# A change to a kernel

A Trainium2 kernel in raw Bass for eight cores. Each change is traced through the code before it is run; then its result is given, and at the end why.

## The inputs

From the reference program:

~~~python
kernel_name = 'mk_seq_preln_d1_jaxref_4096_ecf172'
def setup_inputs(seed: int = 0):
    np.random.seed(seed)
    _w = jnp.asarray
    def _L0_attn_setup():
        import jax, jax.numpy as jnp
        import numpy as np
        B, S, D_IN = (2, 2048, 4096)
        D_OUT, N_HEADS, N_KV = (4096, 32, 8)
        HEAD_DIM = D_OUT // N_HEADS
        GROUP = N_HEADS // N_KV
        CTX = 4096
        ROPE_BASE = 10000.0
        def precompute_rope(head_dim, theta_base, context_length):
            inv_freq = 1.0 / theta_base ** (jnp.arange(0, head_dim, 2, dtype=jnp.float32) / head_dim)
            pos = jnp.arange(context_length, dtype=jnp.float32)
            angles = pos[:, None] * inv_freq[None, :]
            angles = jnp.concatenate([angles, angles], axis=1)
            return (jnp.cos(angles), jnp.sin(angles))
        def compute_rope(x, cos, sin):
            s, hd = (x.shape[2], x.shape[3])
            x1, x2 = (x[..., :hd // 2], x[..., hd // 2:])
            rotated = jnp.concatenate([-x2, x1], axis=-1)
            c = cos[:s][None, None]
            si = sin[:s][None, None]
            return x * c + rotated * si
        key = jax.random.key(seed)
        kx, kq, kk, kv, ko = jax.random.split(key, 5)
        scale = 0.02
        x = jax.random.normal(kx, (B, S, D_IN), dtype=jnp.float32)
        Wq = jax.random.normal(kq, (D_IN, D_OUT), dtype=jnp.float32) * scale
        Wk = jax.random.normal(kk, (D_IN, N_KV * HEAD_DIM), dtype=jnp.float32) * scale
        Wv = jax.random.normal(kv, (D_IN, N_KV * HEAD_DIM), dtype=jnp.float32) * scale
        Wo = jax.random.normal(ko, (D_OUT, D_OUT), dtype=jnp.float32) * scale
        cos, sin = precompute_rope(HEAD_DIM, ROPE_BASE, CTX)
        return {'x': x, 'Wq': Wq, 'Wk': Wk, 'Wv': Wv, 'Wo': Wo, 'cos': cos, 'sin': sin}
    _L0_attn_in = _L0_attn_setup()
    def _L0_ffn_setup():
        import jax, jax.numpy as jnp
        import numpy as np
        key = jax.random.key(seed)
        k = jax.random.split(key, 6)
        x = jax.random.normal(k[0], (4, 2048, 4096), jnp.float32)
        W = jax.random.normal(k[1], (4096, 4096), jnp.float32) * 0.02
        bias = jax.random.normal(k[2], (4096,), jnp.float32) * 0.02
        A = jax.random.normal(k[3], (16, 16, 4096), jnp.float32) * 0.02
        Bf = jax.random.normal(k[4], (16, 4096, 16), jnp.float32) * 0.02
        coeffs = jax.random.uniform(k[5], (16,), jnp.float32)
        scales = jnp.full((16,), 0.5, jnp.float32)
        return {'x': x, 'W': W, 'bias': bias, 'A': A, 'Bf': Bf, 'coeffs': coeffs, 'scales': scales}
    _L0_ffn_in = _L0_ffn_setup()
    _d = {
        "L0_attn_x": _L0_attn_in["x"],
        "L0_attn_Wq": _L0_attn_in["Wq"],
        "L0_attn_Wk": _L0_attn_in["Wk"],
        "L0_attn_Wv": _L0_attn_in["Wv"],
        "L0_attn_Wo": _L0_attn_in["Wo"],
        "L0_attn_cos": _L0_attn_in["cos"],
        "L0_attn_sin": _L0_attn_in["sin"],
        "L0_ffn_W": _L0_ffn_in["W"],
        "L0_ffn_bias": _L0_ffn_in["bias"],
        "L0_ffn_A": _L0_ffn_in["A"],
        "L0_ffn_Bf": _L0_ffn_in["Bf"],
        "L0_ffn_coeffs": _L0_ffn_in["coeffs"],
        "L0_ffn_scales": _L0_ffn_in["scales"],
    }
    _x0 = _d["L0_attn_x"]
    _d["L0_attn_x"] = jax.random.normal(jax.random.fold_in(jax.random.key(seed), 1), (8, 2048, 4096), dtype=_x0.dtype)
    del _x0
    return _d
~~~

## The kernel

This version passes the check below. Parts that the changes do not touch are left out, as marked.

~~~python
import math
from contextlib import ExitStack
import numpy as np
import ml_dtypes
import concourse.bass as bass
import concourse.mybir as mybir
from concourse.bass_utils import run_bass_kernel_spmd
F32 = mybir.dt.float32
BF16 = mybir.dt.bfloat16
AF = mybir.ActivationFunctionType
ALU = mybir.AluOpType
AX = mybir.AxisListType
S = 2048
D = 4096
HALF = 1024
NH = 32
NKV = 8
HD = 128
NKC = 32
RSQ = 1.0 / math.sqrt(HD)
EPS = 1e-5
LIFT = 35.0
TINY = 1.0e-18
WO, LORA, FFN, NT = 48, 80, 82, 114
NU = 2 * NT
SEM_NAMES = (
    "cid", "ctri", "csm", "cm", "wrow", "wx", "wxe",
    "w0", "w1", "w2", "xt0", "xt1", "xt2", "xt3", "xtb", "nr", "bs", "la", "lb", "lr", "rs", "xn", "lt", "lc",
    "cs", "sn", "ud", "pf", "t2", "qk", "sqd", "nm", "mx", "mq", "mkx", "mkr", "lk", "hk", "eb", "nb",
    "vt", "vc", "ks0", "ks1", "kl0", "kl1", "sc", "ex", "mk", "av", "da", "dn", "oc", "ln", "rb", "cx",
    "xl0", "xl1", "xl2", "xl3", "xs0", "xs1", "xb", "sw", "ax", "aq",
    "st", "smn", "sm2", "sv", "rr", "fold", "ss", "sb", "xa", "bf0", "bf1", "xf0", "xf1",
    "f2", "ot", "out0", "out1",
)
def unit_order(H):
    if H == 0:
        head = [(0, 0), (1, 0), (2, 0), (0, 1), (1, 1), (2, 1)]
    else:
        head = [(t, b) for t in range(3) for b in (0, 1)]
    return head + [(t, b) for t in range(3, NT) for b in (0, 1)]
USEQ = {(H, t, b): NU * H + i for H in (0, 1) for i, (t, b) in enumerate(unit_order(H))}
ROPE = {u: i for i, u in enumerate(u for u in USEQ if u[1] < WO and u[1] % 6 != 1)}
ROPE_UNITS = list(ROPE)
VNUM = {u: i for i, u in enumerate(u for u in USEQ if u[1] < WO and u[1] % 6 == 1)}
V_UNITS = list(VNUM)
def q_tile(h):
    return 6 * (h // 4) + 2 + h % 4
class Step:
    def __init__(self, H, h, j, pieces, diag, first, final):
        self.H, self.h, self.j = H, h, j
        self.pieces, self.diag, self.first, self.final = pieces, diag, first, final
        self.unit = 64 * H + 2 * h + j
        self.cols = max(c + 512 - q for _, c, q in pieces)
def steps_of(H, h, j):
    n = 4 * (2 * H + j)
    out = [Step(H, h, j, [(n, 0, 0), (n + 1, 512, 128)], 512, True, False),
           Step(H, h, j, [(n + 2, 0, 256), (n + 3, 256, 384)], 256, False, n == 0)]
    return out + [Step(H, h, j, [(k, 0, 0), (k + 1, 512, 0)], None, False, k == n - 2) for k in range(0, n, 2)]
STEPS = [st for H in (0, 1) for h in range(NH) for j in (0, 1) for st in steps_of(H, h, j)]
STEP_END = {}
DIAG = {}
SUMS = [0]
for _n, _st in enumerate(STEPS):
    STEP_END[_st.unit] = _n + 1
    if _st.diag:
        DIAG[_n] = len(DIAG)
    SUMS.append(SUMS[-1] + (3 if _st.diag and _st.final else 2))
def dense_order(H):
    out = []
    for t, b in unit_order(H):
        if t != WO:
            out += [(t, b, kc) for kc in range(NKC)]
        elif b == 0:
            out += [(t, 0, kc) for kc in range(28)] + [(t, 1, kc) for kc in range(28)]
            out += [(t, 0, kc) for kc in range(28, 32)] + [(t, 1, kc) for kc in range(28, 32)]
    return out
def score_places(H):
    base = 0 if H == 0 else STEP_END[63]
    at = {}
    for h in range(NH):
        g, i = divmod(h, 4)
        if g < 6:
# ... lines 83 to 94 left out
class Plan:
    def __init__(self):
        self.after = ({}, {})
        self.vec, self.act, self.pool, self.sync = [], [], [], []
        self.slots = []
        self.dbank = []
        self.pend = []
        self.n = 0
        self.t = 0.0
        self.hk_at = {}
        self.half_ctx = {}
        self.av_at = 0.0
        self.wait_hk = {}
        self.ln_first()
        for H in (0, 1):
            self.half(H)
        for lst in (self.vec, self.act, self.pool, self.sync):
            lst.sort(key=lambda e: e[:2])
    def put(self, lst, t, *what):
        self.n += 1
        lst.append((t, self.n, what))
    def later(self, t, *what):
        self.n += 1
        self.pend.append((t, self.n, what))
        self.pend.sort()
    def ln_tile(self, i, t0):
        for p in range(4):
            self.put(self.vec, t0 + 1.3 * p, "lnst", i, p)
        self.put(self.act, t0 + 5.3, "lnr", i)
        if i >= 8:
            self.put(self.vec, t0 + 6.6, "lnm", i)
        for p in range(4):
            if i < 8:
                self.put(self.vec, t0 + 5.9 + 0.1 * p, "lnx", i, p)
            else:
                self.put(self.act, t0 + 7.0 + 1.2 * p, "lnx", i, p)
        self.later(t0 + 8.5 if i < 8 else t0 + 14.0, "lntr", i, 0)
        self.later(t0 + 10.2 if i < 8 else t0 + 15.2, "lntr", i, 1)
    def ln_first(self):
        for i in range(8):
            if i >= 4:
                self.put(self.sync, 9.0 * (i - 3) + 9.0, "xld", i)
            self.ln_tile(i, 9.0 * (i + 1))
        self.put(self.vec, 50.0, "sneg", 0)
        self.later(100.0, "wexp")
    def emit(self, H, pos, what):
        kind = what[0]
        self.after[H].setdefault(pos, []).append(what)
        t = self.t
        if kind == "score":
            n = what[1]
            st = STEPS[n]
            self.slots.append(what)
            self.t = t = t + 0.216 * sum(512 - q for _, _, q in st.pieces) / 512
            self.put(self.act, t + 0.3, "exp", n)
            if st.diag:
                self.put(self.pool, t + 1.6, "mask", n)
            self.put(self.vec, t + (2.6 if st.diag else 1.7), "dsum", n)
            if st.final:
                self.later(t + (5.6 if st.diag else 4.4), "den", st.unit)
            self.av_at = max(self.av_at + 0.01, t + (3.8 if st.diag else 3.0))
            self.later(self.av_at, "av", n)
        elif kind == "av":
            n = what[1]
            st = STEPS[n]
            self.t = t = t + 0.216 * sum(512 - q for _, _, q in st.pieces) / 512
            if st.final:
                self.put(self.act, t + 0.2, "ocopy", st.unit)
                self.ctx_when_both(st.unit, t + 1.0)
                h = st.h
                if h == 27 and st.j == 1:
                    for i in range(4):
                        self.put(self.sync, t + 1.0, "xl", 64 * H + i)
                if H == 1 and h % 4 == 3 and h < 24 and st.j == 1:
                    self.put(self.sync, t + 1.0, "kl", h // 4 + 2)
        elif kind == "den":
            unit = what[1]
            self.dbank.append(what)
            self.t = t = t + 0.216
            self.put(self.act, t + 0.3, "rb", unit)
            self.ctx_when_both(unit, t + 2.0)
        elif kind == "norm":
            k = what[1]
            H, tile, b = ROPE_UNITS[k]
            g, m = divmod(tile, 6)
            self.dbank.append(what)
            self.t = t = t + 0.216
            self.put(self.vec, t + 0.3, "nmax", k)
            if m == 0 and b == 1:
                self.put(self.vec, t + 0.35, "mkr", H, g)
                self.put(self.act, t + 1.5, "hk", H, g)
                self.hk_at[H, g] = t + 1.5
                for unit, g2 in self.wait_hk.pop((H, g), []):
                    self.put(self.act, t + 1.6, "eb", unit, g2)
                    self.put(self.vec, t + 2.5, "nb", unit)
            elif m >= 2:
                unit = 64 * H + 2 * (4 * g + m - 2) + b
                if (H, g) in self.hk_at:
                    t = max(t, self.hk_at[H, g])
                    self.put(self.act, t + 1.6, "eb", unit, g)
                    self.put(self.vec, t + 2.5, "nb", unit)
                else:
                    self.wait_hk.setdefault((H, g), []).append((unit, g))
        elif kind == "vtr":
            self.dbank.append(what)
            self.t = t = t + 0.4
            self.put(self.act, t + 0.3, "vcopy", what[1])
        elif kind == "lntr":
            self.slots.append(what)
            self.t = t = t + 1.2
            self.put(self.act, t + 0.2, "lcopy", what[1], what[2])
            if what[1:] == (15, 1):
                self.put(self.sync, t + 1.0, "cs", 1)
                self.put(self.vec, t + 9.0, "sneg", 1)
        elif kind == "stat":
            self.slots.append(what)
            self.t = t = t + 1.8
            self.put(self.act, t + 0.2, "smn", what[1])
            self.put(self.vec, t + 1.1, "sv", what[1])
            self.put(self.act, t + 2.6, "srr", what[1])
        elif kind == "ssum":
            self.slots.append(what)
            self.t = t = t + 0.2
            self.put(self.act, t + 0.3, "scopy", what[1])
        elif kind == "wexp":
            self.dbank.append(what)
            self.t = t = t + 0.2
            self.put(self.act, t + 0.3, "wexpc")
    def ctx_when_both(self, unit, t):
        if unit in self.half_ctx:
            self.ctx_t = max(t, self.half_ctx.pop(unit))
            self.put(self.vec, self.ctx_t, "ctx", unit)
        else:
            self.half_ctx[unit] = t
    def unit_begin(self, H, tile, b):
        t = self.t
        if H == 0 and LORA <= tile + 1 < NT:
            self.put(self.vec, t + 2.6, "fold", tile + 1, b)
            if b == 1:
                self.later(t + 8.0, "ssum", tile + 1)
    def unit_end(self, H, tile, b):
        t, pl = self.t, self.put
        u = (H, tile, b)
        if u in ROPE:
            k = ROPE[u]
            pl(self.vec, t + 0.1, "rope1", k)
            pl(self.vec, t + 2.2, "rope2", k)
            pl(self.act, t + 3.2, "sq", k)
            self.later(t + 5.0, "norm", k)
            if H == 0 and tile % 6 == 0 and b == 1:
                pl(self.sync, t + 4.0, "kspill", tile // 6)
        elif u in VNUM:
            pl(self.vec, t + 0.1, "vev", VNUM[u])
            self.later(t + 1.6, "vtr", VNUM[u])
            if H == 0 and b == 1:
                pl(self.sync, t + 4.0, "vspill", tile // 6)
        elif tile < LORA:
            i = 64 * H + 2 * (tile - WO) + b
            pl(self.vec, t + 0.1, "xp", i)
            pl(self.vec, t + 0.9, "ax", i)
            pl(self.act, t + 0.9, "xb", i)
            pl(self.act, t + 1.5, "wsq", i)
            pl(self.vec, t + 2.3, "aq", i)
            pl(self.sync, t + 0.9, "xst", i)
            if 2 * (tile - WO) + b < 60:
                pl(self.sync, t + 1.0, "xl", i + 4)
            if tile == LORA - 1:
                self.later(t + 3.6, "stat", 2 * H + b)
                if b == 1:
                    pl(self.sync, t + 3.0, "xf", 64 * H)
                    pl(self.sync, t + 3.1, "xf", 64 * H + 1)
                    pl(self.pool, t + 0.3, "bload", 32 * H)
                    pl(self.pool, t + 0.3, "bload", 32 * H + 1)
                    if H == 0:
                        self.ln_second(t)
        elif tile < FFN:
            pl(self.vec, t + 0.1, "xa", H, tile - LORA, b)
        else:
            i = 64 * H + 2 * (tile - FFN) + b
            pl(self.vec, t + 0.1, "ffn", i)
            pl(self.sync, t + 2.5, "ost", i)
            if i % 64 < 62:
                pl(self.sync, t + 2.6, "xf", i + 2)
        if b == 1:
            w = NT * H + tile + 3
            if w < 2 * NT:
                pl(self.pool, t + 0.05, "wload", w)
            if FFN <= tile < NT - 2:
                pl(self.pool, t + 0.06, "bload", 32 * H + tile - FFN + 2)
    def ln_second(self, t):
        self.put(self.sync, t + 2.5, "xld", 8)
        for i in range(8, 16):
            t0 = t + 24.0 + 56.0 * (i - 8)
            self.ln_tile(i, t0)
            if i < 15:
                self.put(self.sync, t0 + 12.5, "xld", i + 1)
            else:
                self.put(self.sync, t0 + 12.5, "kl", 0)
                self.put(self.sync, t0 + 12.6, "kl", 1)
    def ready(self, H, pos):
        while self.pend and self.pend[0][0] <= self.t:
            self.emit(H, pos, self.pend.pop(0)[2])
    def until(self, H, pos, what):
        while any(e[2] == what for e in self.pend):
            t, _, done = self.pend.pop(0)
            self.t = max(self.t, t)
            self.emit(H, pos, done)
    def half(self, H):
        places = score_places(H)
        for pos, (tile, b, kc) in enumerate(dense_order(H)):
            if H == 0 and kc == 0 and (tile, b) == (0, 0):
                self.until(H, -1, ("lntr", 3, 1))
            if H == 0 and kc == 0 and (tile, b) == (0, 1):
                self.until(H, pos - 1, ("lntr", 7, 1))
            if (tile, b, kc) == (WO, 0, 28):
                self.until(H, pos - 1, ("den", 64 * H + 63))
                self.t = max(self.t, self.ctx_t + 1.0)
            if kc == 0:
                self.unit_begin(H, tile, b)
            self.t += 0.216
            if kc == NKC - 1:
                if tile >= FFN:
                    self.t += 0.432
                self.unit_end(H, tile, b)
            for n in places.get(pos, ()):
                self.emit(H, pos, ("score", n))
            self.ready(H, pos)
PLAN = Plan()
DBANK_BEFORE = dict(zip(PLAN.dbank[1:], PLAN.dbank))
SLOT_OF = {}
for _n, _w in enumerate(PLAN.slots):
    SLOT_OF[_w] = _n
class B:
    def __init__(self):
# ... lines 329 to 331 left out
        self.x_tm = ap(nc.dram_tensor("x_tm", [S, D], F32, kind="ExternalInput"))
        self.x_b = ap(nc.dram_tensor("x_b", [32, 4, 128, 512], F32, kind="ExternalInput"))
        self.wt = ap(nc.dram_tensor("wt", [NT, 128, D], F32, kind="ExternalInput"))
        self.bft = ap(nc.dram_tensor("bft", [32, 128, 256], F32, kind="ExternalInput"))
        self.cosT = ap(nc.dram_tensor("cosT", [HD, S], F32, kind="ExternalInput"))
        self.sinT = ap(nc.dram_tensor("sinT", [HD, S], F32, kind="ExternalInput"))
        self.bias2d = ap(nc.dram_tensor("bias2d", [128, 32], F32, kind="ExternalInput"))
        self.coef = ap(nc.dram_tensor("coef", [16, 1], F32, kind="ExternalInput"))
        self.scal = ap(nc.dram_tensor("scal", [16, 1], F32, kind="ExternalInput"))
        self.emat = ap(nc.dram_tensor("emat", [16, 256], F32, kind="ExternalInput"))
        self.identc = ap(nc.dram_tensor("identc", [128, 128], F32, kind="ExternalInput"))
        self.tric = ap(nc.dram_tensor("tric", [128, 2, 128], F32, kind="ExternalInput"))
        self.k_sp = ap(nc.dram_tensor("k_sp", [NKV, 128, HALF], BF16, kind="Internal"))
        self.v_sp = ap(nc.dram_tensor("v_sp", [NKV, 128, HALF], BF16, kind="Internal"))
        self.xprime = ap(nc.dram_tensor("xprime", [32, 4, 128, 512], F32, kind="Internal"))
        self.out_b = ap(nc.dram_tensor("out_b", [32, 4, 128, 512], F32, kind="ExternalOutput"))
        st = ExitStack()
        E = st.enter_context
        sb = lambda name, shape, dt: E(nc.sbuf_tensor(name, shape, dt))
# ... lines 351 to 386 left out
        self.RS = sb("RS", [128, 2], F32)
        self.NMR = sb("NMR", [128, 2], F32)
        self.PS = E(nc.psum_tensor("PS", [128, 4096], F32))
        self.s = {n: E(nc.semaphore("s_" + n)) for n in SEM_NAMES}
        block = E(nc.Block())
        block.sync(self.sync_program)
        block.gpsimd(self.gpsimd_program)
        block.tensor(self.tensor_program)
# ... lines 395 to 397 left out
    def ln_arena(self, H):
        return self.RA if H == 0 else self.RB
    def ctx_arena(self, H):
        return self.RB if H == 0 else self.RA
    def col(self, region, kc, b):
        return region[:, kc * 1024 + b * 512:kc * 1024 + (b + 1) * 512]
    def pbank(self, u):
        return self.PS[:, (u % 2) * 512:(u % 2 + 1) * 512]
    def slot(self, what):
        i = SLOT_OF[what] % 2
        return self.PS[:, 1024 * (i + 1):1024 * (i + 2)]
    def obank(self):
        return self.PS[:, 3072:3584]
    def dbank(self):
        return self.PS[:, 3584:4096]
    def trig(self, H):
        return self.X0 if H == 0 else self.X1
    def qhead(self, H, h):
        q = (self.X1 if H == 0 else self.X0)[:, :].bitcast(BF16)
        return q[:, (h % 4) * 1024:(h % 4 + 1) * 1024]
    def kfm(self, g):
        return self.KV[:, g % 2, 0:2048]
    def vtok(self, g, kt):
        return self.KV[:, g % 2, 2048 + kt * 128:2048 + (kt + 1) * 128]
    def estep(self, n):
        return self.ER[:, (n % 4) * 1024:(n % 4 + 1) * 1024]
    def xtile(self, i):
        if i < 8:
            return self.RB[:, (i % 4) * 8192:(i % 4 + 1) * 8192].bitcast(F32)
        return self.KV[:, :, :].rearrange("p a b -> p (a b)").bitcast(F32)
    def xnorm(self, i):
        if i < 8:
            return self.KV[:, 1, :]
        return self.X1[:, :].bitcast(BF16)
    def xin(self, i):
        return self.KV[:, 0, (i % 4) * 1024:(i % 4 + 1) * 1024].bitcast(F32)
    def wsq(self):
        return self.SQ[:, :, :].rearrange("p a b -> p (a b)").bitcast(F32)
    def acc(self, H, which, b):
        return self.trig(H)[:, which * 1024 + b * 512:which * 1024 + (b + 1) * 512]
    def xa(self, ec, b):
        return self.ER[:, ec * 1024 + b * 512:ec * 1024 + (b + 1) * 512]
    def bfw(self, d, ec):
        o = 2048 + (d % 2) * 256 + ec * 128
        return self.ER[:, o:o + 128]
    def stmp(self):
        return self.ER[:, 2560:2816].bitcast(F32)
    def sync_program(self, sp):
# ... lines 446 to 453 left out
        sp.dma_start(self.BIAS[:, :], self.bias2d).then_inc(s["csm"], 16)
        for _, _, (kind, *a) in PLAN.sync:
            if kind == "xld":
                self.sync_x(sp, *a)
            elif kind == "cs":
# ... lines 459 to 466 left out
                self.sync_residual(sp, *a)
            elif kind == "xst":
                self.sync_xprime_out(sp, *a)
            elif kind == "xf":
                self.sync_xprime_in(sp, *a)
            else:
                self.sync_out(sp, *a)
        sp.wait_ge(s["out0"], 16 * 64)
        sp.wait_ge(s["out1"], 16 * 64)
    def sync_x(self, sp, i):
        s = self.s
        if i < 8:
            sp.wait_ge(s["xn"], 4 * (i - 3))
            sem = s["xt%d" % (i % 4)]
        else:
            if i == 8:
                sp.wait_ge(s["pf"], USEQ[0, LORA - 1, 1] + 1)
                sp.wait_ge(s["ks0"], 32 * 4)
                sp.wait_ge(s["ks1"], 32 * 4)
            else:
                sp.wait_ge(s["xn"], 4 * i)
            sem = s["xtb"]
        sp.dma_start(self.xtile(i), self.x_tm[i * 128:(i + 1) * 128, :]).then_inc(sem, 16)
    def sync_trig(self, sp, H):
        s = self.s
        if H == 1:
            sp.wait_ge(s["lt"], 32)
        c = self.trig(H)
        sp.dma_start(c[:, 0:1024], self.cosT[:, H * HALF:(H + 1) * HALF]).then_inc(s["cs"], 16)
        sp.dma_start(c[:, 1024:2048], self.sinT[:, H * HALF:(H + 1) * HALF]).then_inc(s["cs"], 16)
    def sync_k_out(self, sp, g):
        s = self.s
        sp.wait_ge(s["qk"], ROPE[0, 6 * g, 1] + 1)
        sp.dma_start(self.k_sp[g], self.kfm(g)[:, 0:1024]).then_inc(s["ks%d" % (g % 2)], 16)
    def sync_v_out(self, sp, g):
        s = self.s
        sp.wait_ge(s["vc"], 2 * g + 2)
        sp.dma_start(self.v_sp[g], self.KV[:, g % 2, 2048:3072]).then_inc(s["ks%d" % (g % 2)], 16)
    def sync_kv_in(self, sp, g):
        s = self.s
        if g == 0:
            sp.wait_ge(s["xn"], 64)
        if g >= 2:
            sp.wait_ge(s["av"], STEP_END[64 + 8 * (g - 2) + 7])
        sp.dma_start(self.kfm(g)[:, 0:1024], self.k_sp[g]).then_inc(s["kl%d" % (g % 2)], 16)
        sp.dma_start(self.KV[:, g % 2, 2048:3072], self.v_sp[g]).then_inc(s["kl%d" % (g % 2)], 16)
    def sync_residual(self, sp, i):
        s = self.s
        H, r = divmod(i, 64)
        if r < 4:
            sp.wait_ge(s["av"], STEP_END[64 * H + 55])
            if H == 0:
                sp.wait_ge(s["ks0"], 32 * 4)
        else:
            sp.wait_ge(s["pf"], USEQ[H, WO + (r - 4) // 2, r % 2] + 1)
        sp.dma_start(self.xin(i), self.x_b[r // 2, 2 * H + r % 2]).then_inc(s["xl%d" % (i % 4)], 16)
    def sync_xprime_out(self, sp, i):
        s = self.s
        H, r = divmod(i, 64)
        sp.wait_ge(s["pf"], USEQ[H, WO + r // 2, r % 2] + 1)
        sp.dma_start(self.xprime[r // 2, 2 * H + r % 2], self.TT[:, i % 2, :]).then_inc(s["xs%d" % (i % 2)], 16)
    def sync_xprime_in(self, sp, i):
        s = self.s
        H, r = divmod(i, 64)
        if r < 2:
            sp.wait_ge(s["xs%d" % r], 16 * 32 * (H + 1))
            sp.wait_ge(s["cx"], 64 * (H + 1))
        else:
            sp.wait_ge(s["ot"], i - 1)
        sp.dma_start(self.RC[:, i % 2, :], self.xprime[r // 2, 2 * H + r % 2]).then_inc(s["xf%d" % (i % 2)], 16)
    def sync_out(self, sp, i):
        s = self.s
        H, r = divmod(i, 64)
        sp.wait_ge(s["ot"], i + 1)
        sp.dma_start(self.out_b[r // 2, 2 * H + r % 2], self.TT[:, i % 2, :]).then_inc(s["out%d" % (i % 2)], 16)
    def gpsimd_program(self, po):
        s = self.s
        po.dma_start(self.IDB[:, :], self.identc).then_inc(s["cid"], 16)
        self.pool_weights(po, 0)
        po.wait_ge(s["xt3"], 16)
        self.pool_weights(po, 1)
        po.wait_ge(s["xt0"], 32)
        self.pool_weights(po, 2)
        po.dma_start(self.TRI[:, :, :], self.tric).then_inc(s["ctri"], 16)
# ... lines 551 to 557 left out
    def pool_weights(self, po, w):
        s = self.s
        if w >= 3:
            H, t = divmod(w - 3, NT)
            po.wait_ge(s["ud"], USEQ[H, t, 1] + 1)
            if H == 0 and t >= LORA:
                po.wait_ge(s["fold"], 2 * (t - LORA) + 2)
        dst = self.WS[:, w % 3, :, :].rearrange("p k c -> p (k c)")
        po.dma_start(dst, self.wt[w % NT]).then_inc(s["w%d" % (w % 3)], 16)
    def pool_lora(self, po, i):
        s = self.s
        H, d = divmod(i, 32)
        if d >= 2:
            po.wait_ge(s["ud"], USEQ[H, FFN + d - 2, 1] + 1)
        else:
            po.wait_ge(s["cx"], 64 * (H + 1))
        o = 2048 + (d % 2) * 256
        po.dma_start(self.ER[:, o:o + 256], self.bft[d]).then_inc(s["bf%d" % (d % 2)], 16)
    def pool_mask(self, po, n):
        s = self.s
        if DIAG[n] == 0:
            po.wait_ge(s["ctri"], 16)
        gap = STEPS[n].diag
        e = self.estep(n)[:, 0:2 * gap].rearrange("p (r c) -> p r c", r=2)[:, :, 0:128]
        po.wait_ge(s["ex"], n + 1)
        po.tensor_tensor(e, e, self.TRI[:, :, :], ALU.mult).then_inc(s["mk"], 1)
    def tensor_program(self, pe):
        s = self.s
        pe.wait_ge(s["cid"], 16)
        for H in (0, 1):
            self.tensor_between(pe, H, -1)
            for pos, (t, b, kc) in enumerate(dense_order(H)):
                self.tensor_dense(pe, H, t, b, kc)
                self.tensor_between(pe, H, pos)
    def tensor_between(self, pe, H, pos):
        for kind, *a in PLAN.after[H].get(pos, ()):
            if kind == "score":
                self.tensor_scores(pe, *a)
# ... lines 596 to 611 left out
    def tensor_dense(self, pe, H, t, b, kc):
        s = self.s
        u, w = USEQ[H, t, b], NT * H + t
        if kc == 0:
# ... lines 616 to 618 left out
            if t == 0:
                pe.wait_ge(s["lc"], 8 * (b + 1) if H == 0 else 32)
            if t == FFN:
                pe.wait_ge(s["xa"], 4 * H + 3 + b)
# ... lines 623 to 637 left out
    def slot_free(self, pe, what):
        s = self.s
        n = SLOT_OF[what] - 2
        if n < 0:
            return
        kind, *a = PLAN.slots[n]
        if kind == "score":
            pe.wait_ge(s["ex"], a[0] + 1)
        elif kind == "lntr":
            pe.wait_ge(s["lc"], 2 * a[0] + a[1] + 1)
        elif kind == "stat":
            pe.wait_ge(s["sv"], a[0] + 1)
        else:
            pe.wait_ge(s["sb"], a[0] - LORA + 1)
    def dbank_free(self, pe, what):
        s = self.s
        kind, *a = DBANK_BEFORE.get(what, (None,))
        if kind == "den":
            pe.wait_ge(s["ln"], a[0] + 1)
        elif kind == "norm":
            pe.wait_ge(s["mx"], a[0] + 1)
        elif kind == "vtr":
            pe.wait_ge(s["vc"], a[0] + 1)
        elif kind == "wexp":
            pe.wait_ge(s["wxe"], 1)
    def tensor_scores(self, pe, n):
        s, st = self.s, STEPS[n]
        H, h, j, g = st.H, st.h, st.j, st.h // 4
        if st.first:
            pe.wait_ge(s["qk"], max(ROPE[H, q_tile(h), j], ROPE[H, 6 * g, j]) + 1)
            if H == 1 and h % 4 == 0 and j == 0:
                pe.wait_ge(s["kl%d" % (g % 2)], 32 * (g // 2 + 1))
        self.slot_free(pe, ("score", n))
# ... lines 671 to 675 left out
    def tensor_av(self, pe, n):
        s, st = self.s, STEPS[n]
        H, h, j, g = st.H, st.h, st.j, st.h // 4
        if st.first:
            pe.wait_ge(s["vc"], VNUM[H, 6 * g + 1, j] + 1)
            if st.unit >= 1:
                pe.wait_ge(s["oc"], st.unit)
        if st.diag:
            pe.wait_ge(s["mk"], DIAG[n] + 1)
        else:
            pe.wait_ge(s["ex"], n + 1)
        e = self.estep(n)
        for i, (kt, c, q0) in enumerate(st.pieces):
            first, final = st.first and i == 0, st.final and i == 1
            part = e[:, c:c + 512 - q0]
            mm = pe.matmul(self.obank()[:, q0:512], self.vtok(g, kt), part, start=first, stop=final)
        mm.then_inc(s["av"], 1)
    def tensor_den(self, pe, unit):
        s = self.s
        pe.wait_ge(s["da"], SUMS[STEP_END[unit]])
        self.dbank_free(pe, ("den", unit))
        pe.matmul(self.dbank(), self.ONES2[:, :], self.ACCB[:, unit % 2, :],
                  start=True, stop=True).then_inc(s["dn"], 1)
    def tensor_norm(self, pe, k):
        s = self.s
        if k == 0:
            pe.wait_ge(s["cm"], 4)
        pe.wait_ge(s["sqd"], k + 1)
        self.dbank_free(pe, ("norm", k))
        pe.matmul(self.dbank(), self.ONES2[:, :], self.SQ[:, k % 2, :],
                  start=True, stop=True).then_inc(s["nm"], 1)
    def tensor_v(self, pe, v):
        s = self.s
        pe.wait_ge(s["pf"], USEQ[V_UNITS[v]] + 1)
        self.dbank_free(pe, ("vtr", v))
        ps = self.dbank().bitcast(BF16)
        for i in range(4):
            mm = pe.transpose(ps[:, i * 128:(i + 1) * 128], self.VS[:, i * 128:(i + 1) * 128],
                              self.IDB[:, :])
        mm.then_inc(s["vt"], 1)
    def tensor_ln(self, pe, i, part):
        s = self.s
        pe.wait_ge(s["xn"], 4 * i + 2 * part + 2)
        self.slot_free(pe, ("lntr", i, part))
        ps, xn = self.slot(("lntr", i, part)).bitcast(BF16), self.xnorm(i)
        for k in range(16):
            c = (16 * part + k) * 128
            mm = pe.transpose(ps[:, k * 128:(k + 1) * 128], xn[:, c:c + 128], self.IDB[:, :])
        mm.then_inc(s["lt"], 1)
    def tensor_stat(self, pe, i):
        s = self.s
        H, b = divmod(i, 2)
        pe.wait_ge(s["aq"], 64 * H + 63 + b)
        self.slot_free(pe, ("stat", i))
        ps = self.slot(("stat", i))
        pe.matmul(ps[:, 0:512], self.ONESD[:, :], self.acc(H, 0, b), start=True, stop=True)
        pe.matmul(ps[:, 512:1024], self.ONESD[:, :], self.acc(H, 1, b),
                  start=True, stop=True).then_inc(s["st"], 1)
    def tensor_wsum(self, pe, t):
        s = self.s
        pe.wait_ge(s["fold"], 2 * (t - LORA) + 2)
        self.slot_free(pe, ("ssum", t))
        pe.matmul(self.slot(("ssum", t))[:, 0:1], self.stmp(), self.ONE1[:, :],
                  start=True, stop=True).then_inc(s["ss"], 1)
    def tensor_wexp(self, pe):
        s = self.s
        pe.wait_ge(s["wrow"], 1)
        self.dbank_free(pe, ("wexp",))
        ps, em = self.dbank(), self.RC[0:16, 0, 0:256]
        pe.matmul(ps[:, 0:1], em[:, 0:128], self.WROW[:, :], start=True, stop=True)
        pe.matmul(ps[:, 1:2], em[:, 128:256], self.WROW[:, :], start=True, stop=True).then_inc(s["wx"], 1)
    def vector_program(self, ve):
# ... lines 748 to 751 left out
        ve.memset(self.EPSC[:, :], EPS).then_inc(s["cm"], 1)
        for _, _, (kind, *a) in PLAN.vec:
            if kind == "lnst":
                self.vector_ln_stats(ve, *a)
            elif kind == "lnx":
                self.vector_ln_norm(ve, *a)
            elif kind == "lnm":
                self.vector_ln_shift(ve, *a)
            elif kind == "sneg":
                self.vector_trig(ve, *a)
            elif kind == "rope1":
# ... lines 763 to 791 left out
    def vector_ln_stats(self, ve, i, p):
        s, xt = self.s, self.xtile(i)
        if p == 0:
            if i < 8:
                ve.wait_ge(s["xt%d" % (i % 4)], 16 * (i // 4 + 1))
            else:
                ve.wait_ge(s["xtb"], 16 * (i - 7))
        for c in (2 * p, 2 * p + 1):
            bn = ve.bn_stats(self.BST[:, i % 2, c, :], xt[:, c * 512:(c + 1) * 512])
        bn.then_inc(s["bs"], 1)
        if p == 3:
            ve.wait_ge(s["bs"], 5 * i + 4)
            if i >= 2:
                ve.wait_ge(s["rs"], i - 1)
            ve.bn_aggr(self.MV[:, i % 2, :], self.BST[:, i % 2, :, :]).then_inc(s["bs"], 1)
    def vector_ln_norm(self, ve, i, p):
        s, xt, xn = self.s, self.xtile(i), self.xnorm(i)
        c = slice(p * 1024, (p + 1) * 1024)
        ve.wait_ge(s["rs"], i + 1)
        if i >= 1:
            ve.wait_ge(s["lt"], 2 * (i - 1) + p // 2 + 1)
        ve.tensor_scalar(xn[:, c], xt[:, c], self.MV[:, i % 2, 0:1], self.RS[:, i % 2:i % 2 + 1],
                         ALU.subtract, ALU.mult).then_inc(s["xn"], 1)
    def vector_ln_shift(self, ve, i):
        s = self.s
        ve.wait_ge(s["rs"], i + 1)
        if i >= 10:
            ve.wait_ge(s["xn"], 4 * (i - 1))
        ve.tensor_scalar(self.NMR[:, i % 2:i % 2 + 1], self.MV[:, i % 2, 0:1], self.RS[:, i % 2:i % 2 + 1],
                         -1.0, ALU.mult, ALU.mult).then_inc(s["nr"], 1)
    def vector_trig(self, ve, H):
        s = self.s
        sn = self.trig(H)[0:64, 1024:2048]
        ve.wait_ge(s["cs"], 32 * (H + 1))
        ve.tensor_scalar_mul(sn, sn, -1.0).then_inc(s["sn"], 1)
        if H == 0:
            ve.wait_ge(s["csm"], 64)
            ve.tensor_mul(self.WROW[:, :], self.CS16[:, 0:1], self.CS16[:, 1:2]).then_inc(s["wrow"], 1)
    def vector_rope_products(self, ve, k):
        s = self.s
        H, t, b = ROPE_UNITS[k]
# ... lines 833 to 839 left out
        if k >= 1:
            ve.wait_ge(s["qk"], k)
        if t == 0 and b == 0:
            ve.wait_ge(s["sn"], H + 1)
            if H == 1:
# ... lines 845 to 849 left out
    def vector_rope_sum(self, ve, k):
        s = self.s
        H, t, b = ROPE_UNITS[k]
        g, m = divmod(t, 6)
        if m == 0:
            dst = self.kfm(g)[:, H * 1024 + b * 512:H * 1024 + (b + 1) * 512]
            if b == 0 and g >= 2:
                ve.wait_ge(s["av"], STEP_END[64 * H + 8 * (g - 2) + 7])
                if H == 0:
                    ve.wait_ge(s["ks%d" % (g % 2)], 32 * (g // 2))
            if H == 0 and g == 1 and b == 0:
                ve.wait_ge(s["lt"], 16)
        else:
            h = 4 * g + m - 2
            dst = self.qhead(H, h)[:, b * 512:(b + 1) * 512]
            if b == 0 and h >= 4:
                ve.wait_ge(s["sc"], STEP_END[64 * H + 2 * (h - 4) + 1])
        ve.wait_ge(s["pf"], USEQ[H, t, b] + 1)
        ve.tensor_add(dst, self.TT[:, 0, :], self.TT[:, 1, :]).then_inc(s["qk"], 1)
    def vector_v(self, ve, v):
        s = self.s
        u = USEQ[V_UNITS[v]]
        ve.wait_ge(s["ud"], u + 1)
        if v >= 1:
            ve.wait_ge(s["vt"], v)
        ve.tensor_copy(self.VS[:, :], self.pbank(u)).then_inc(s["pf"], 1)
    def vector_norm_max(self, ve, k):
        s = self.s
        H, t, b = ROPE_UNITS[k]
# ... lines 879 to 893 left out
    def vector_key_max(self, ve, H, g):
        s = self.s
        ve.wait_ge(s["mx"], ROPE[H, 6 * g, 1] + 1)
        if 8 * H + g > 0:
            ve.wait_ge(s["hk"], 8 * H + g)
        ve.tensor_reduce(self.MK1[:, :], self.MKC[:, g, 0:2 * H + 2], AX.X, ALU.max).then_inc(s["mkx"], 1)
        ve.wait_ge(s["mkx"], 8 * H + g + 1)
        ve.tensor_scalar_max(self.MK1[:, :], self.MK1[:, :], TINY).then_inc(s["mkr"], 1)
    def vector_bound(self, ve, unit):
        s, c = self.s, slice(unit % 16, unit % 16 + 1)
        ve.wait_ge(s["eb"], unit + 1)
        if unit >= 16:
            ve.wait_ge(s["ex"], STEP_END[unit - 16])
        ve.tensor_scalar(self.NEGB[:, c], self.EB[:, c], -RSQ, LIFT, ALU.mult, ALU.add).then_inc(s["nb"], 1)
    def vector_sum_e(self, ve, n):
        s, st, e = self.s, STEPS[n], self.estep(n)
# ... lines 910 to 934 left out
    def vector_ctx(self, ve, unit):
        s = self.s
        H, r = divmod(unit, 64)
        ve.wait_ge(s["oc"], unit + 1)
        ve.wait_ge(s["rb"], unit + 1)
        ve.tensor_mul(self.col(self.ctx_arena(H), r // 2, r % 2), self.OC[:, unit % 2, :],
                      self.RC[:, unit % 2, :]).then_inc(s["cx"], 1)
    def vector_xprime(self, ve, i):
        s = self.s
        H, r = divmod(i, 64)
# ... lines 945 to 954 left out
    def vector_sum_x(self, ve, i):
        s = self.s
        H, r = divmod(i, 64)
        a = self.acc(H, 0, r % 2)
        ve.wait_ge(s["pf"], USEQ[H, WO + r // 2, r % 2] + 1)
        if r < 2:
            ve.tensor_copy(a, self.TT[:, i % 2, :]).then_inc(s["ax"], 1)
        else:
            ve.wait_ge(s["ax"], i - 1)
            ve.tensor_add(a, a, self.TT[:, i % 2, :]).then_inc(s["ax"], 1)
    def vector_sum_sq(self, ve, i):
        s = self.s
        H, r = divmod(i, 64)
        a = self.acc(H, 1, r % 2)
        ve.wait_ge(s["sw"], i + 1)
        if r < 2:
            ve.tensor_copy(a, self.wsq()).then_inc(s["aq"], 1)
        else:
            ve.wait_ge(s["aq"], i - 1)
            ve.tensor_add(a, a, self.wsq()).then_inc(s["aq"], 1)
    def vector_var(self, ve, i):
        s = self.s
        H, b = divmod(i, 2)
        mn = self.acc(H, 0, b)
        ve.wait_ge(s["cx"], 64 * (H + 1))
        if b == 1:
            ve.wait_ge(s["sv"], i)
        ve.wait_ge(s["smn"], i + 1)
        ve.tensor_mul(self.OC[:, 0, :], mn, mn).then_inc(s["sm2"], 1)
        ve.wait_ge(s["sm2"], i + 1)
        ve.tensor_sub(self.acc(H, 1, b), self.slot(("stat", i))[:, 512:1024],
                      self.OC[:, 0, :]).then_inc(s["sv"], 1)
    def vector_fold(self, ve, t, part):
        s, c = self.s, slice(64 * part, 64 * (part + 1))
        ve.wait_ge(s["w%d" % (t % 3)], 16 * (t // 3 + 1))
        if t > LORA:
            ve.wait_ge(s["ss"], t - LORA)
        ve.tensor_reduce(self.stmp()[:, c], self.WS[:, t % 3, :, c].rearrange("p k c -> p c k"),
                         AX.X, ALU.add).then_inc(s["fold"], 1)
# ... lines 994 to 1009 left out
        H, r = divmod(i, 64)
# ... lines 1011 to 1032 left out
    def scalar_program(self, ac):
        s = self.s
        ac.wait_ge(s["cm"], 4)
        for _, _, (kind, *a) in PLAN.act:
            if kind == "lnr":
                self.scalar_ln_scale(ac, *a)
            elif kind == "lnx":
                self.scalar_ln_norm(ac, *a)
            elif kind == "lcopy":
# ... lines 1042 to 1063 left out
                self.scalar_rstd(ac, *a)
            elif kind == "scopy":
                self.scalar_wsum(ac, *a)
            else:
                ac.wait_ge(s["wx"], 1)
                ac.copy(self.WEXP[:, :], self.dbank()[:, 0:2]).then_inc(s["wxe"], 1)
    def scalar_ln_scale(self, ac, i):
        s = self.s
        ac.wait_ge(s["bs"], 5 * i + 5)
        if i >= 1:
            ac.wait_ge(s["rs"], i)
        if i >= 2:
            ac.wait_ge(s["xn"], 4 * (i - 1))
        ac.activation(self.LV[:, :], self.MV[:, i % 2, 1:2], AF.Ln, bias=self.EPSC[:, :]).then_inc(s["la"], 1)
        ac.wait_ge(s["la"], i + 1)
        ac.activation(self.RS[:, i % 2:i % 2 + 1], self.LV[:, :], AF.Exp, scale=-0.5).then_inc(s["rs"], 1)
    def scalar_ln_norm(self, ac, i, p):
        s, c = self.s, slice(p * 1024, (p + 1) * 1024)
        ac.wait_ge(s["nr"], i - 7)
        if i >= 9:
            ac.wait_ge(s["lt"], 2 * (i - 1) + p // 2 + 1)
        ac.activation(self.xnorm(i)[:, c], self.xtile(i)[:, c], AF.Identity, bias=self.NMR[:, i % 2:i % 2 + 1],
                      scale=self.RS[:, i % 2:i % 2 + 1]).then_inc(s["xn"], 1)
    def scalar_ln_copy(self, ac, i, part):
        s = self.s
        H, r = divmod(i, 8)
        dst = self.ln_arena(H)[:, :].rearrange("p (k t) -> p k t", k=32)
        dst = dst[:, 16 * part:16 * (part + 1), r * 128:(r + 1) * 128]
        src = self.slot(("lntr", i, part)).bitcast(BF16).rearrange("p (k t) -> p k t", k=16)
        ac.wait_ge(s["lt"], 2 * i + part + 1)
        ac.copy(dst, src).then_inc(s["lc"], 1)
    def scalar_square(self, ac, k):
        s = self.s
        H, t, b = ROPE_UNITS[k]
        g, m = divmod(t, 6)
        if m == 0:
            src = self.kfm(g)[:, H * 1024 + b * 512:H * 1024 + (b + 1) * 512]
        else:
            src = self.qhead(H, 4 * g + m - 2)[:, b * 512:(b + 1) * 512]
        ac.wait_ge(s["qk"], k + 1)
        if k >= 2:
            ac.wait_ge(s["nm"], k - 1)
        ac.activation(self.SQ[:, k % 2, :], src, AF.Square).then_inc(s["sqd"], 1)
    def scalar_key_bound(self, ac, H, g):
        s = self.s
        ac.wait_ge(s["mkr"], 8 * H + g + 1)
        if 8 * H + g > 0:
            ac.wait_ge(s["hk"], 8 * H + g)
        ac.activation(self.LK[:, :], self.MK1[:, :], AF.Ln).then_inc(s["lk"], 1)
        ac.wait_ge(s["lk"], 8 * H + g + 1)
        ac.mul(self.HK[:, g:g + 1], self.LK[:, :], 0.5).then_inc(s["hk"], 1)
    def scalar_bound(self, ac, unit, g):
# ... lines 1116 to 1120 left out
        if unit >= 1:
            ac.wait_ge(s["eb"], unit)
        ac.activation(self.LQ[:, :], self.MQ[:, c], AF.Ln).then_inc(s["lb"], 1)
        ac.wait_ge(s["lb"], unit + 1)
        ac.activation(self.EB[:, c], self.LQ[:, :], AF.Exp, bias=self.HK[:, g:g + 1],
                      scale=0.5).then_inc(s["eb"], 1)
    def scalar_v(self, ac, v):
        s = self.s
        H, t, b = V_UNITS[v]
        g = t // 6
        kt = 8 * H + 4 * b
        dst = self.KV[:, g % 2, 2048 + kt * 128:2048 + (kt + 4) * 128]
        if b == 0 and g >= 2:
            ac.wait_ge(s["av"], STEP_END[64 * H + 8 * (g - 2) + 7])
            if H == 0:
                ac.wait_ge(s["ks%d" % (g % 2)], 32 * (g // 2))
        if H == 1 and g == 0 and b == 0:
            ac.wait_ge(s["xn"], 64)
        ac.wait_ge(s["vt"], v + 1)
        ac.copy(dst, self.dbank().bitcast(BF16)[:, 0:512]).then_inc(s["vc"], 1)
    def scalar_exp(self, ac, n):
        s, st = self.s, STEPS[n]
        c = st.unit % 16
        if st.first:
            ac.wait_ge(s["nb"], st.unit + 1)
        if n >= 4:
            ac.wait_ge(s["av"], n - 3)
            ac.wait_ge(s["da"], SUMS[n - 3])
        ac.wait_ge(s["sc"], n + 1)
        ac.activation(self.estep(n)[:, 0:st.cols], self.slot(("score", n))[:, 0:st.cols], AF.Exp,
                      bias=self.NEGB[:, c:c + 1], scale=RSQ).then_inc(s["ex"], 1)
    def scalar_o(self, ac, unit):
        s = self.s
        if unit >= 2:
            ac.wait_ge(s["cx"], unit - 1)
        if unit == 64:
            ac.wait_ge(s["ot"], 64)
        ac.wait_ge(s["av"], STEP_END[unit])
        ac.copy(self.OC[:, unit % 2, :], self.obank()).then_inc(s["oc"], 1)
    def scalar_recip(self, ac, unit):
# ... lines 1161 to 1170 left out
        ac.wait_ge(s["ln"], unit + 1)
        ac.activation(rc, rc, AF.Exp, scale=-1.0).then_inc(s["rb"], 1)
    def scalar_xprime(self, ac, i):
        s = self.s
        H, r = divmod(i, 64)
        ac.wait_ge(s["pf"], USEQ[H, WO + r // 2, r % 2] + 1)
        ac.copy(self.col(self.ln_arena(H), r // 2, r % 2), self.TT[:, i % 2, :]).then_inc(s["xb"], 1)
    def scalar_xsquare(self, ac, i):
        s = self.s
        if i >= 1:
            ac.wait_ge(s["aq"], i)
        ac.activation(self.wsq(), self.TT[:, i % 2, :], AF.Square).then_inc(s["sw"], 1)
    def scalar_mean(self, ac, i):
        s = self.s
        H, b = divmod(i, 2)
        ac.wait_ge(s["st"], i + 1)
        ac.mul(self.acc(H, 0, b), self.slot(("stat", i))[:, 0:512], -1.0).then_inc(s["smn"], 1)
    def scalar_rstd(self, ac, i):
        s = self.s
        H, b = divmod(i, 2)
        v = self.acc(H, 1, b)
        ac.wait_ge(s["sv"], i + 1)
        ac.activation(v, v, AF.Ln, bias=self.EPSC[:, :]).then_inc(s["lr"], 1)
        ac.wait_ge(s["lr"], i + 1)
        ac.activation(v, v, AF.Exp, scale=-0.5).then_inc(s["rr"], 1)
    def scalar_wsum(self, ac, t):
        s = self.s
        ac.wait_ge(s["ss"], t - LORA + 1)
        ac.copy(self.STAB[:, t - LORA:t - LORA + 1], self.slot(("ssum", t))[:, 0:1]).then_inc(s["sb"], 1)
def _consts():
    tric = np.zeros((128, 2, 128), dtype=np.float32)
    tric[:, :, :] = (np.arange(128)[:, None] <= np.arange(128)[None, :])[:, None, :]
    emat = np.zeros((16, 256), dtype=np.float32)
    for p in range(128):
        emat[p // 16, p] = 1.0
        emat[8 + p // 16, 128 + p] = 1.0
    identc = np.eye(128, dtype=np.float32)
    return tric, emat, identc
def _tiles(w):
    n = w.shape[1] // 128
    return w.reshape(32, 128, n, 128).transpose(2, 1, 0, 3).reshape(n, 128, D)
# ... lines 1212 to 1247 left out
~~~

## The check

Each version is built for the chip and then run in the instruction-level simulator with its race detector on. The run must end, and the outputs must be finite and agree with the reference within bounds. A version can fail by a data race, a semaphore race, a deadlock, NaN or inf, wrong values, a read of memory that it has not written, or a refusal by the build. The simulator fills memory that was never written with NaN and refuses most reads of bytes that still belong to an earlier tile.

## Change 1, to the kernel above

~~~diff
--- before.py
+++ after.py
@@ -25,7 +25,7 @@
 NU = 2 * NT
 SEM_NAMES = (
     "cid", "ctri", "csm", "cm", "wrow", "wx", "wxe",
-    "w0", "w1", "w2", "xt0", "xt1", "xt2", "xt3", "xtb", "nr", "bs", "la", "lb", "lr", "rs", "xn", "lt", "lc",
+    "w0", "w1", "w2", "xt0", "xt1", "xt2", "xt3", "xtb", "nr", "bs", "la", "lb", "lr", "rs", "xn", "xm", "lt", "lc",
     "cs", "sn", "ud", "pf", "t2", "qk", "sqd", "nm", "mx", "mq", "mkx", "mkr", "lk", "hk", "eb", "nb",
     "vt", "vc", "ks0", "ks1", "kl0", "kl1", "sc", "ex", "mk", "av", "da", "dn", "oc", "ln", "rb", "cx",
     "xl0", "xl1", "xl2", "xl3", "xs0", "xs1", "xb", "sw", "ax", "aq",
@@ -104,6 +104,7 @@
         self.hk_at = {}
         self.half_ctx = {}
         self.av_at = 0.0
+        self.bank_at = 0.0
         self.wait_hk = {}
         self.ln_first()
         for H in (0, 1):
@@ -121,20 +122,22 @@
         for p in range(4):
             self.put(self.vec, t0 + 1.3 * p, "lnst", i, p)
         self.put(self.act, t0 + 5.3, "lnr", i)
-        if i >= 8:
+        if i < 8:
+            self.put(self.vec, t0 + 5.8, "lnm", i)
+            for p in (0, 1):
+                self.put(self.vec, t0 + 5.9 + 0.1 * p, "lnx", i, p)
+                self.put(self.act, t0 + 6.0 + 0.1 * p, "lnx", i, p + 2)
+        else:
             self.put(self.vec, t0 + 6.6, "lnm", i)
-        for p in range(4):
-            if i < 8:
-                self.put(self.vec, t0 + 5.9 + 0.1 * p, "lnx", i, p)
-            else:
+            for p in range(4):
                 self.put(self.act, t0 + 7.0 + 1.2 * p, "lnx", i, p)
-        self.later(t0 + 8.5 if i < 8 else t0 + 14.0, "lntr", i, 0)
-        self.later(t0 + 10.2 if i < 8 else t0 + 15.2, "lntr", i, 1)
+        self.later(t0 + 8.0 if i < 8 else t0 + 18.0, "lntr", i, 0)
+        self.later(t0 + 9.2 if i < 8 else t0 + 21.0, "lntr", i, 1)
     def ln_first(self):
         for i in range(8):
             if i >= 4:
-                self.put(self.sync, 9.0 * (i - 3) + 9.0, "xld", i)
-            self.ln_tile(i, 9.0 * (i + 1))
+                self.put(self.sync, 7.5 * (i - 3) + 9.0, "xld", i)
+            self.ln_tile(i, 7.5 * (i + 1) + (0.0 if i < 4 else 6.0))
         self.put(self.vec, 50.0, "sneg", 0)
         self.later(100.0, "wexp")
     def emit(self, H, pos, what):
@@ -151,7 +154,7 @@
                 self.put(self.pool, t + 1.6, "mask", n)
             self.put(self.vec, t + (2.6 if st.diag else 1.7), "dsum", n)
             if st.final:
-                self.later(t + (5.6 if st.diag else 4.4), "den", st.unit)
+                self.later(t + (5.0 if st.h == NH - 1 else 9.0), "den", st.unit)
             self.av_at = max(self.av_at + 0.01, t + (3.8 if st.diag else 3.0))
             self.later(self.av_at, "av", n)
         elif kind == "av":
@@ -240,7 +243,7 @@
             pl(self.vec, t + 0.1, "rope1", k)
             pl(self.vec, t + 2.2, "rope2", k)
             pl(self.act, t + 3.2, "sq", k)
-            self.later(t + 5.0, "norm", k)
+            self.later(t + 7.5, "norm", k)
             if H == 0 and tile % 6 == 0 and b == 1:
                 pl(self.sync, t + 4.0, "kspill", tile // 6)
         elif u in VNUM:
@@ -292,8 +295,14 @@
                 self.put(self.sync, t0 + 12.5, "kl", 0)
                 self.put(self.sync, t0 + 12.6, "kl", 1)
     def ready(self, H, pos):
-        while self.pend and self.pend[0][0] <= self.t:
-            self.emit(H, pos, self.pend.pop(0)[2])
+        for e in [e for e in self.pend if e[0] <= self.t]:
+            one_bank = e[2][0] in ("den", "norm", "vtr", "wexp")
+            if one_bank and self.t < self.bank_at:
+                continue
+            self.pend.remove(e)
+            self.emit(H, pos, e[2])
+            if one_bank:
+                self.bank_at = self.t + 2.4
     def until(self, H, pos, what):
         while any(e[2] == what for e in self.pend):
             t, _, done = self.pend.pop(0)
@@ -476,7 +485,8 @@
     def sync_x(self, sp, i):
         s = self.s
         if i < 8:
-            sp.wait_ge(s["xn"], 4 * (i - 3))
+            sp.wait_ge(s["xn"], 2 * (i - 3))
+            sp.wait_ge(s["xm"], 2 * (i - 3))
             sem = s["xt%d" % (i % 4)]
         else:
             if i == 8:
@@ -484,7 +494,7 @@
                 sp.wait_ge(s["ks0"], 32 * 4)
                 sp.wait_ge(s["ks1"], 32 * 4)
             else:
-                sp.wait_ge(s["xn"], 4 * i)
+                sp.wait_ge(s["xm"], 16 + 4 * (i - 8))
             sem = s["xtb"]
         sp.dma_start(self.xtile(i), self.x_tm[i * 128:(i + 1) * 128, :]).then_inc(sem, 16)
     def sync_trig(self, sp, H):
@@ -505,7 +515,7 @@
     def sync_kv_in(self, sp, g):
         s = self.s
         if g == 0:
-            sp.wait_ge(s["xn"], 64)
+            sp.wait_ge(s["xm"], 48)
         if g >= 2:
             sp.wait_ge(s["av"], STEP_END[64 + 8 * (g - 2) + 7])
         sp.dma_start(self.kfm(g)[:, 0:1024], self.k_sp[g]).then_inc(s["kl%d" % (g % 2)], 16)
@@ -715,7 +725,12 @@
         mm.then_inc(s["vt"], 1)
     def tensor_ln(self, pe, i, part):
         s = self.s
-        pe.wait_ge(s["xn"], 4 * i + 2 * part + 2)
+        if i >= 8:
+            pe.wait_ge(s["xm"], 16 + 4 * (i - 8) + 2 * part + 2)
+        elif part == 0:
+            pe.wait_ge(s["xn"], 2 * i + 2)
+        else:
+            pe.wait_ge(s["xm"], 2 * i + 2)
         self.slot_free(pe, ("lntr", i, part))
         ps, xn = self.slot(("lntr", i, part)).bitcast(BF16), self.xnorm(i)
         for k in range(16):
@@ -803,6 +818,8 @@
             ve.wait_ge(s["bs"], 5 * i + 4)
             if i >= 2:
                 ve.wait_ge(s["rs"], i - 1)
+                ve.wait_ge(s["nr"], i - 1)
+                ve.wait_ge(s["xn"], min(16, 2 * (i - 1)))
             ve.bn_aggr(self.MV[:, i % 2, :], self.BST[:, i % 2, :, :]).then_inc(s["bs"], 1)
     def vector_ln_norm(self, ve, i, p):
         s, xt, xn = self.s, self.xtile(i), self.xnorm(i)
@@ -815,8 +832,8 @@
     def vector_ln_shift(self, ve, i):
         s = self.s
         ve.wait_ge(s["rs"], i + 1)
-        if i >= 10:
-            ve.wait_ge(s["xn"], 4 * (i - 1))
+        if i >= 2:
+            ve.wait_ge(s["xm"], 2 * (i - 1) if i < 10 else 16 + 4 * (i - 9))
         ve.tensor_scalar(self.NMR[:, i % 2:i % 2 + 1], self.MV[:, i % 2, 0:1], self.RS[:, i % 2:i % 2 + 1],
                          -1.0, ALU.mult, ALU.mult).then_inc(s["nr"], 1)
     def vector_trig(self, ve, H):
@@ -1073,17 +1090,19 @@
         if i >= 1:
             ac.wait_ge(s["rs"], i)
         if i >= 2:
-            ac.wait_ge(s["xn"], 4 * (i - 1))
+            ac.wait_ge(s["xn"], min(16, 2 * (i - 1)))
+            ac.wait_ge(s["nr"], i - 1)
+            ac.wait_ge(s["xm"], 2 * (i - 1) if i < 10 else 16 + 4 * (i - 9))
         ac.activation(self.LV[:, :], self.MV[:, i % 2, 1:2], AF.Ln, bias=self.EPSC[:, :]).then_inc(s["la"], 1)
         ac.wait_ge(s["la"], i + 1)
         ac.activation(self.RS[:, i % 2:i % 2 + 1], self.LV[:, :], AF.Exp, scale=-0.5).then_inc(s["rs"], 1)
     def scalar_ln_norm(self, ac, i, p):
         s, c = self.s, slice(p * 1024, (p + 1) * 1024)
-        ac.wait_ge(s["nr"], i - 7)
-        if i >= 9:
+        ac.wait_ge(s["nr"], i + 1)
+        if i >= 1 and i != 8:
             ac.wait_ge(s["lt"], 2 * (i - 1) + p // 2 + 1)
         ac.activation(self.xnorm(i)[:, c], self.xtile(i)[:, c], AF.Identity, bias=self.NMR[:, i % 2:i % 2 + 1],
-                      scale=self.RS[:, i % 2:i % 2 + 1]).then_inc(s["xn"], 1)
+                      scale=self.RS[:, i % 2:i % 2 + 1]).then_inc(s["xm"], 1)
     def scalar_ln_copy(self, ac, i, part):
         s = self.s
         H, r = divmod(i, 8)
@@ -1135,7 +1154,7 @@
             if H == 0:
                 ac.wait_ge(s["ks%d" % (g % 2)], 32 * (g // 2))
         if H == 1 and g == 0 and b == 0:
-            ac.wait_ge(s["xn"], 64)
+            ac.wait_ge(s["xm"], 48)
         ac.wait_ge(s["vt"], v + 1)
         ac.copy(dst, self.dbank().bitcast(BF16)[:, 0:512]).then_inc(s["vc"], 1)
     def scalar_exp(self, ac, n):
~~~

### Trace

1. Hunks in diff order.
 - `SEM_NAMES` gains `xm`.
 - `Plan` gains `bank_at`.
 - `ln_tile`: for i < 8 `lnm` is added on Vector, pieces 0,1 of `lnx` stay on Vector, and pieces 2,3 go to Scalar. The `lntr` due times change.
 - `ln_first`: the tile spacing falls from 9.0 to 7.5, plus 6.0 for i >= 4.
 - `emit`: the `den` delay becomes 9.0, or 5.0 for the last head.
 - `unit_end`: the `norm` delay becomes 7.5.
 - `ready`: it scans a snapshot and spaces the users of `dbank()` by 2.4.
 - `sync_x`, `sync_kv_in`, `tensor_ln`, `scalar_v`: `xn` thresholds are split into `xn` and `xm`.
 - `vector_ln_stats`, `vector_ln_shift`, `scalar_ln_scale`: new waits guard `MV`, `NMR` and `RS`.
 - `scalar_ln_norm`: the `nr` threshold and the condition of the `lt` wait change, and it increments `xm`.

2. Counts of `xn` and `xm`. Vector adds 2 per tile for i < 8, so `xn` ends at 16. Scalar adds 2 per tile for i < 8 (16 in all), then 4 per tile for 8..15, so `xm` ends at 48. The wait `sp.wait_ge(s["xm"], 48)` in `sync_kv_in` and the one in `scalar_v` are met exactly at the end. In `sync_x`, i = 4 needs 2 and 2, which is tile 0 complete; i = 9 needs 20, which is tile 8 complete. Each semaphore has one incrementing engine. These counts close.

3. `tensor_ln` reads 16 blocks of 128 columns per part, so part 0 covers pieces 0,1 and part 1 covers pieces 2,3. For i = 3, part 0 waits `xn` >= 8 and part 1 waits `xm` >= 8; each means that its two pieces of tile 3 are written. For i = 8, part 0 waits `xm` >= 18, its first two pieces. For i = 15, part 1 waits 16 + 28 + 4 = 48. This closes.

4. Is `xnorm` overwritten too early? For i < 8 it is `KV[:, 1, :]`, one buffer. Vector pieces wait `lt` >= 2(i-1)+1, the part 0 transposes of the previous tile. Scalar pieces, p = 2 or 3, wait 2(i-1)+2, part 1. The exemption at i = 8 is a move to `X1`, a different buffer. `if i >= 1 and i != 8:` closes it as far as tile 7's reads are concerned.

5. `MV`, `RS`, `NMR` are indexed i % 2. At i = 2 the `bn_aggr` waits `rs` >= 1, `nr` >= 1, `xn` >= 2: all readers of tile 0's `MV`. The `RS` write at i = 2 waits `xn` >= 2, `nr` >= 1, `xm` >= 2. At i = 9, `xm` >= 16 is tile 7; at i = 10, 20 is tile 8. The `NMR` write uses the same thresholds. The Scalar operands (Identity with a [128,1] bias and scale) have the form tiles 8..15 already use. Nothing here is loose.

6. The plan's times fix the queue order, because `lst.sort(key=lambda e: e[:2])` sorts each engine's list by planned time. A faster LayerNorm therefore moves later entries forward relative to entries with fixed times. One fixed time is left for Vector in `ln_first`: `self.put(self.vec, 50.0, "sneg", 0)`. Which Vector entries now land on either side of 50.0?

7. The first trips of `half(0)`: at pos 0, `self.until(H, -1, ("lntr", 3, 1))` pops the pending list. Tile t0 values are 7.5, 15, 22.5, 30. `lntr 3 0` is due at 38.0 and emit adds 1.2, giving 39.2. `lntr 3 1` is due at 30 + 9.2 = 39.2, and after emit `self.t` = 40.4. `wexp` at 100 and `lntr 4 0` at 43.5 + 8.0 = 51.5 stay pending.

8. Unit (0, 0, b=0) then runs 32 passes of `self.t += 0.216`, that is 6.912, to 47.31. `ready` has nothing due before 51.5. `score_places` is partly left out, but a score in this unit would precede any query tile: its `st.first` wait needs `ROPE[H, q_tile(h), j]` with `q_tile` at least 2, so none is expected there. `unit_begin` adds nothing, since tile + 1 = 1 is below `LORA`.

9. `unit_end(0, 0, 0)`: the unit is in `ROPE` with k = 0, so `pl(self.vec, t + 0.1, "rope1", k)` is put at 47.41 and `rope2` at 49.51. Both sort before `sneg 0` at 50.0. In the version before the change the sum was: `lntr 3 1` due at 36 + 10.2 = 46.2, t = 47.4 after emit, `lntr 4 0` (due 53.5) and `lntr 4 1` (due 55.2) emitted inside the unit at 1.2 each, unit end 56.7, `rope1` at 56.8, after `sneg`. The order has been reversed.

10. Does that order matter? The printed part of `vector_rope_products` has `if t == 0 and b == 0:` then `ve.wait_ge(s["sn"], H + 1)`. For k = 0 this waits `sn` >= 1. The printed increment is `ve.tensor_scalar_mul(sn, sn, -1.0).then_inc(s["sn"], 1)` in `vector_trig`, which is the `sneg` entry on the same Vector queue, now behind `rope1`. The Trainium skill states that VectorE's queue is strict FIFO, so the wait cannot be passed by the instruction that would satisfy it. Vector stops for ever at its first rope.

11. Can anything else raise `sn`? `vector_program` builds its instructions in `PLAN.vec` order; some dispatch lines are left out, but the visible branch for `sneg` calls `self.vector_trig`. No printed line elsewhere increments `sn`, and Sync's trig loads increment `cs`. The first rope therefore has no other source.

12. What stalls with it: Vector entries after 47.41 include `lnst` for tile 5 (t0 = 51.0) onward and the `lnx` entries of tile 4 (49.4, 49.5). `tensor_ln` for tile 4 waits `xn` >= 10, and `xn` stays at 8. PE then blocks at the transposes, Scalar at `rs` and `nr` waits, and Sync's final `out0` wait is never met.

13. Remaining places. The one-bank spacing in `ready` can put `den` or `norm` later than before. `vector_sum_e` and `score_places` are partly left out, so its effect on `ACCB` and on `nb` before `exp` cannot be settled. `DBANK_BEFORE` still follows emission order, so bank handover stays consistent.

14. Weighing: the LayerNorm semaphores count correctly and the buffers are guarded. The reversed order of `rope1` 0 at 47.41 and `sneg` 0 at 50.0 on one in-order queue follows from the plan's fixed numbers, so it is met on every schedule. The forecast is a hang at Vector's wait on `sn`, before any output is written.

Verdict before the run: it deadlocks (chance of passing: 3 in 100).

### Result

The version deadlocked.

~~~text
DeadlockException: Deadlock detected!
simulate(): machine quiescent with 5 timeline(s) still parked — deadlock:
  Core 0: DVE waits for an instruction of its own.
  Core 0: DVE is stuck at I-24551 (EventSemaphore, just before kernel.py:864): s_sn (Sem126) is 0 and must be >= 1. DVE I-24567 (TensorScalarPtr, kernel.py:843) would add 1, but comes 16 instructions after this wait, on the same engine; 1 more instruction would add to it.
  Core 0: PE is stuck at I-2512 (EventSemaphore, just before kernel.py:738): s_xn (Sem121) is 8 and must be >= 10. DVE I-24560 (TensorScalarPtr, kernel.py:830) would add 1, but comes 9 instructions after I-24551, where DVE is stuck; 7 more instructions would add to it.
  Core 0: ACT is stuck at I-34083 (EventSemaphore, just before kernel.py:1104): s_nr (Sem115) is 4 and must be >= 5. DVE I-24557 (TensorScalarPtr, kernel.py:837) would add 1, but comes 6 instructions after I-24551, where DVE is stuck; 11 more instructions would add to it.
  Core 0: PL is stuck at I-1187 (EventSemaphore, just before kernel.py:576): s_ud (Sem127) is 1 and must be >= 4. PE I-2562 (Matmult, kernel.py:639) would add 1, but comes 50 instructions after I-2512, where PE is stuck; 454 more instructions would add to it.
  Core 0: SP is stuck at I-68 (EventSemaphore, just before kernel.py:510): s_qk (Sem130) is 0 and must be >= 3. DVE I-24565 (TensorTensor, kernel.py:885) would add 1, but comes 14 instructions after I-24551, where DVE is stuck; 159 more instructions would add to it.
~~~

## Why change 1 failed

Another version passed the same check. Against the failing version:

~~~diff
--- before.py
+++ after.py
@@ -138,7 +138,7 @@
             if i >= 4:
                 self.put(self.sync, 7.5 * (i - 3) + 9.0, "xld", i)
             self.ln_tile(i, 7.5 * (i + 1) + (0.0 if i < 4 else 6.0))
-        self.put(self.vec, 50.0, "sneg", 0)
+        self.put(self.vec, 36.0, "sneg", 0)
         self.later(100.0, "wexp")
     def emit(self, H, pos, what):
         kind = what[0]
@@ -243,7 +243,7 @@
             pl(self.vec, t + 0.1, "rope1", k)
             pl(self.vec, t + 2.2, "rope2", k)
             pl(self.act, t + 3.2, "sq", k)
-            self.later(t + 7.5, "norm", k)
+            self.later(t + (5.0 if tile == WO - 1 else 7.5), "norm", k)
             if H == 0 and tile % 6 == 0 and b == 1:
                 pl(self.sync, t + 4.0, "kspill", tile // 6)
         elif u in VNUM:
~~~

`PLAN.vec` is sorted by planned time and becomes Vector's instruction order. The faster LayerNorm spacing gives tile 3 a `t0` of 30. Its `lntr 3 1` is due at 39.2, PE time becomes 40.4, and unit (0, 0, 0) ends 32 × 0.216 = 6.912 later at 47.312. `rope1` for k = 0 therefore lands at 47.41, while `self.put(self.vec, 50.0, "sneg", 0)` stays at 50.0.

`rope1` carries `ve.wait_ge(s["sn"], H + 1)`. The only printed increment of `sn` is in `vector_trig`, now later on the same engine. The message says so: `s_sn` is 0, and I-24567, which would add 1, comes 16 instructions after the wait. The deciding rule, in-order issue on VectorE, is in the Trainium skill (strict FIFO); the message confirms it. In the passing kernel, `rope1` fell near 56.8, after `sneg`.

The repair's hunk 1 moves `sneg` to 36.0, before 47.41, and cures the order. Hunk 2 changes only `norm` for the tile before `WO` and does not touch this.

A chip would hang too (not run): an in-order queue cannot pass its own unmet wait.

The trace in hindsight. Steps 6 to 10 decided it: the fixed 50.0, the unit end at 47.31, and `sn` raised only behind its own waiter.

One detail is false: step 12 has Scalar block at `rs` waits as well. Scalar raises `rs` itself, in `scalar_ln_scale`, and the message shows it stuck on `nr` alone. The verdict does not rest on it.

Recounted: 40.4 + 6.912 = 47.312, `rope1` 47.41, `rope2` 49.51; formerly 47.4 and 56.8. The message confirms the rest of step 12 for PE and Scalar: `s_xn` is 8 against 10, and ACT is stuck on `s_nr`, 4 against 5.

Step 8 leaned on left-out `score_places`, and step 11 on left-out `vector_program` lines; the message supports both, naming one more later increment of `sn`. Step 13's doubt about one-bank spacing is not settled by the deadlock; the passing version keeps that spacing, so the simulator accepts it there.

To carry over. When planned times that sort an engine's queue are shortened, recompute the position of every entry left at a fixed time, and check that no wait on that engine now precedes the same engine's increment that it needs.
